# A change to a kernel

A Trainium2 kernel in raw Bass. Each change is traced through the code before it is run; then its result is given, and at the end why.

## The inputs

From the reference program:

~~~python
kernel_name = 'mk_macaron_d2_jaxref_r8_36fe85'
~~~

The reference program's inputs, by name, type and shape:

~~~text
L0_attn_x: float32 [8, 256, 128]
L0_attn_Wq: float32 [128, 128]
L0_attn_bq: float32 [128]
L0_attn_Wk: float32 [128, 128]
L0_attn_bk: float32 [128]
L0_attn_Wv: float32 [128, 128]
L0_attn_bv: float32 [128]
L0_attn_Wo: float32 [128, 128]
L0_attn_bo: float32 [128]
L0_attn_Wd: float32 [64, 64]
L0_attn_bd: float32 [64]
L0_attn_Wg: float32 [64, 128]
L0_attn_bg: float32 [64]
L0_attn_Wgp: float32 [128, 64]
L0_attn_bgp: float32 [128]
L0_ffn_gate_w: float32 [128, 8]
L0_ffn_dense_1_w: float32 [8, 512, 128]
L0_ffn_dense_1_b: float32 [8, 512]
L0_ffn_dense_2_w: float32 [8, 128, 256]
L0_ffn_dense_2_b: float32 [8, 128]
L1_attn_source_embedding: float32 [256, 128]
L1_attn_value_embedding: float32 [256, 128]
L1_attn_Wq: float32 [128, 1024]
L1_attn_bq: float32 [1024]
L1_attn_Wk: float32 [128, 1024]
L1_attn_bk: float32 [1024]
L1_attn_Wv: float32 [128, 1024]
L1_attn_bv: float32 [1024]
L1_attn_Wo: float32 [1024, 128]
L1_attn_bo: float32 [128]
L1_attn_ln_g: float32 [128]
L1_attn_ln_b: float32 [128]
L1_ffn_W1: float32 [8, 256, 128]
L1_ffn_b1: float32 [8, 256]
L1_ffn_W2: float32 [8, 128, 256]
L1_ffn_b2: float32 [8, 128]
L1_ffn_Wg: float32 [8, 128]
L1_ffn_bg: float32 [8]
~~~

## The kernel

This version passes the check below. Parts that the changes do not touch are left out, as marked.

~~~python
import itertools
from contextlib import ExitStack
import numpy as np
import concourse.bass as bass
from concourse import mybir
P = 128
F32 = mybir.dt.float32
BF16 = mybir.dt.bfloat16
U32 = mybir.dt.uint32
ALU = mybir.AluOpType
ACT = mybir.ActivationFunctionType
B, S, D = 8, 256, 128
T = B * S
NT = T // P
# ... lines 15 to 51 left out
def build(nc, packed, packed_b, x_in, out):
    ctx = ExitStack()
    with ctx:
# ... lines 55 to 101 left out
        lg, mx, dif, th = sb("lg", NT * E), sb("mx", NT * 8), sb("dif", NT), sb("th", NT)
# ... lines 103 to 161 left out
        R = sems("route", "stats mv veps rstd xn T xnT logits lg top ids dif th pwe pw O")
# ... lines 163 to 187 left out
        PLACE_PART = 3
        PLACES = 3 * PLACE_PART + 35
# ... lines 190 to 202 left out
        class Sorted:
            def __init__(self, i, parts, w0, order=(0, 1, 2)):
# ... lines 205 to 210 left out
                self.place0 = PLACES * i
# ... lines 212 to 233 left out
        D0 = Dense(0, Part(0, 0, 0, 3, 0), 0)
        S0 = Sorted(0, [Part(1 + n, 0, 1 + n, n, 1, 1, True, 0) for n in range(3)], E)
# ... lines 236 to 241 left out
        PARTS_ = sorted([u.m for u in (D0, D1, D2, D3)] + [m for g in (S0, S1, S2, S3) for m in g.parts], key=lambda m: m.q)
        for m in PARTS_:
            m.scattered = max([g.i + 1 for g in (S0, S1, S2, S3) if g.stage < m.stage and m.c in [n.c for n in g.parts]], default=0)
# ... lines 245 to 253 left out
        def pe_T(e, m):
            e.wait_ge(R["xn"], m.q + 1)
            after(e, R["xnT"], m.q)
            for t in range(CT):
                i = e.transpose(m.T[:, t * P:t * P + P], xnS[:, m.tile(t)], cst("ident"))
            i.then_inc(R["T"], 1)
        def pe_logits(e, m):
            e.wait_ge(R["xnT"], m.q + 1)
            after(e, R["lg"], m.q)
# ... lines 263 to 267 left out
        def pe_rank_part(e, m):
            b, lo = m.rank, m.slot * CT * E
            e.wait_ge(R["O"], 3 * m.g.i + m.n + 1)
            e.wait_ge(R["lg"], m.q + 1)
            e.matmul(b[:, 0:CT * E], upto[:, :], O[:, lo:lo + CT * E], start=True, stop=False)
            for t in range(1, CT):
                e.matmul(b[:, t * E:CT * E], ones16[:, :], O[:, lo:lo + (CT - t) * E], start=False, stop=t == CT - 1)
            for t in range(CT):
                i = e.matmul(b[:, CT * E:CT * E + E], ones16[:, :], O[:, lo + t * E:lo + t * E + E], start=t == 0, stop=t == CT - 1)
            i.then_inc(M["rank"], 1)
# ... lines 278 to 314 left out
            i.then_inc(F["y"], 1)
        def pe_dense(e, u, beside, start=0):
            for j in range(start, 2 * E + 2):
                if j < 2 * E:
                    pe_dense_first(e, u, j)
                if j % 2 and j >= 3:
                    pe_dense_second(e, u, (j - 3) // 2)
                beside(e, j)
        def pe_block_T(e, g, n):
            b = g.first + n
            e.wait_ge(s_xl[b % XSLOTS], 16 * (b // XSLOTS + 1))
            after(e, M["bTe"], b)
            for t in range(tiles(n)):
                i = e.transpose(g.T[:, t * P:t * P + P], xb[b % XSLOTS][:, t * P:t * P + P], cst("ident"))
            i.then_inc(M["bT"], 1)
        def pe_block_first(e, g, n):
            b = g.first + n
            w = ws[(g.w0 + n) % SLOTS]
            e.wait_ge(M["bTe"], b + 1)
            loaded(e, g.w0 + n)
            after(e, M["hb"], b - 1)
            for s in range(2 if g.glu else 1):
                for a in range(2):
                    f = (2 * a + s) * P if g.glu else a * P
                    i = e.matmul(g.hid(b, s, a)[:, 0:width(n)], w[:, f:f + P], xbT[b % 2][:, 0:width(n)], start=True, stop=True)
                i.then_inc(M["h"], 1 if g.glu else 2)
        def pe_block_second(e, g, n):
            b = g.first + n
            w = W[g.k]["w2"]
            e.wait_ge(M["hb"], b + 1)
            after(e, M["ye"], b - 1)
            if n < 2 and g is not S1:
                e.wait_ge(F["x"], g.xs)
            for t in range(tiles(n)):
                for a in range(2):
                    i = e.matmul(bank[2 + b % 2][:, t * P:t * P + P], hbM[:, half(b)][:, a * width(n) + t * P:a * width(n) + t * P + P],
                                 ws[(g.w0 + n) % SLOTS][:, w + a * D:w + a * D + D], start=a == 0, stop=a == 1)
            i.then_inc(M["y"], 1)
        def pe_blocks(e, g, beside, start=-AHEAD_T):
            for n in range(start, NBLK):
                if n + AHEAD_T < NBLK:
                    pe_block_T(e, g, n + AHEAD_T)
                if 0 <= n + AHEAD_F < NBLK:
                    pe_block_first(e, g, n + AHEAD_F)
                if n >= 0:
                    pe_block_second(e, g, n)
                    beside(e, n)
        def pe_beside_d0(e, j):
            p1, p2, p3 = S0.parts
            if j == 0:
                pe_logits(e, D0.m)
# ... lines 366 to 385 stand in the diff
                e.wait_ge(M["off"], p3.nth)
                pe_combT(e, D0)
            elif j == 11:
                pe_b2(e, D0)
        def pe_a0_T(e, b):
            e.wait_ge(A["xn"], b + 1)
            after(e, A["gate"], b)
            values_read(e, sum(a <= 8 * (b - 1) for a in VALUES_A0))
            for t in range(2):
                i = e.transpose(bank[0][:, t * P:t * P + P], xn[:, t * P:t * P + P], cst("ident"))
            i.then_inc(A["T"], 1)
        def pe_a0_q(e, b):
            e.wait_ge(A["xT"], b + 1)
            for n in range(2):
                i = e.matmul(bank[0][:, n * S:n * S + S], cst("a0_wq", n * P, n * P + P), axT[:, :], start=True, stop=True)
            i.then_inc(A["q"], 1)
        def pe_a0_k(e, b):
            e.wait_ge(A["qe"], b + 1)
            for n in range(2):
                i = e.matmul(bank[0][:, n * S:n * S + S], cst("a0_wk", n * P, n * P + P), axT[:, :], start=True, stop=True)
            i.then_inc(A["k"], 1)
        def pe_a0_V(e, b):
            e.wait_ge(A["ke"], b + 1)
            for t in range(2):
                e.matmul(bank[0][:, t * P:t * P + P], axT[:, t * P:t * P + P], cst("a0_wv"), start=True, stop=True)
            e.matmul(bank[0][0:64, S:S + 1], cst("a0_wg"), xsum[:, :], start=True, stop=True).then_inc(A["V"], 1)
        def pe_a0_gp(e, b):
            e.wait_ge(A["Ve"], b + 1)
            e.matmul(bank[0][:, 0:1], cst("a0_wgp", rows=slice(0, 64)), gsm[:, 1:2], start=True, stop=True).then_inc(A["gp"], 1)
        LEAD, S_FIRST = 3, 5
        def scores(a):
            return a + min(a, LEAD)
        def searched(n):
            k = n - S_FIRST - 2
            return min(5 * max(min(k, 4), 0) + 3 * max(k - 4, 0), LEAD * TK)
        def ahead(n):
            k = n - S_FIRST
            return (k // 2, k % 2) if 0 <= k < 2 * LEAD else None
        def pe_a0_S(e, a):
            p, n, qt = a // 8 % 2, a % 4 // 2, a // 4 % 2
            if a % 8 == 0:
                e.wait_ge(A["ke"], a // 8 + 1)
            after(e, A["c"], scores(a))
            for j in range(2):
                r = slice(32 * (a % 2 * 2 + j), 32 * (a % 2 * 2 + j) + DH0)
                i = e.matmul(bank[4 + j][:, 0:S], qT[p][r, n * S + qt * P:n * S + qt * P + P],
                             kT[p][r, n * S:n * S + S], start=True, stop=True)
            i.then_inc(A["S"], 1)
        def pe_a0_S1(e, a, j):
            e.wait_ge(A["ke"], 1)
            after(e, A["c"], 2 * a + j)
# ... lines 437 to 511 left out
        def pe_a0(e):
            for a in range(8 * B):
# ... lines 514 to 516 left out
                if b > 0 and r == 3:
                    if b in (3, 5):
                        e.wait_ge(R["lg"], S1.parts[b // 4].q + 1)
# ... lines 520 to 526 left out
                if a in T_A0:
# ... lines 528 to 531 left out
                    pe_T(e, S1.parts[T_A0[a]])
                elif a in LOGITS_A0:
                    pe_logits(e, S1.parts[LOGITS_A0[a]])
                if a in RANK_A0:
                    if RANK_A0[a] < 2:
                        e.wait_ge(A["x"], a // 8 - 1)
                    pe_rank_part(e, S1.parts[RANK_A0[a]])
# ... lines 539 to 666 left out
        def pe_a1_step(e, p):
# ... lines 668 to 673 left out
            elif p in RANK_A1:
                e.wait_ge(C["ln"], FB + p + 3)
                pe_rank_part(e, S3.parts[RANK_A1[p]])
# ... lines 677 to 700 left out
            if p in T_A1:
                pe_a1_free6(e, FB + p + 5)
                pe_T(e, S3.parts[T_A1[p]])
            if p in LOGITS_A1:
                e.wait_ge(R["lg"], S3.parts[LOGITS_A1[p]].q + 1)
# ... lines 706 to 709 left out
        def pe_beside_s1(e, n):
# ... lines 711 to 714 left out
            elif n == 6:
                pe_T(e, D1.m)
            elif n == 8:
                pe_logits(e, D1.m)
            elif n == 11:
                e.wait_ge(R["lg"], D1.m.q + 1)
# ... lines 721 to 725 left out
        def pe_beside_d1(e, j):
            p1 = S2.parts[0]
            if j == 11:
                pe_T(e, p1)
            elif j == 12:
                pe_logits(e, p1)
            elif j == 14:
                pe_rank_part(e, p1)
            elif j == 16:
                pe_values(e, VALUES_D1[j])
            elif j == 17:
                e.wait_ge(F["b2x"], D1.i + 1)
                pe_T(e, D2.m)
                pe_values(e, VALUES_D1[j])
                pe_logits(e, D2.m)
        def pe_beside_d2(e, j):
            p1, p2, p3 = S2.parts
            if j == 3:
                values_read(e, 8)
                pe_T(e, p2)
            elif j == 4:
                pe_logits(e, p2)
            elif j == 5:
                pe_rank_part(e, p2)
            elif j == 6:
                e.wait_ge(R["lg"], D2.m.q + 1)
                pe_T(e, p3)
            elif j == 7:
                pe_logits(e, p3)
            elif j == 9:
                e.wait_ge(M["off"], p2.nth)
                pe_rank_part(e, p3)
            elif j == 10:
                e.wait_ge(R["lg"], p3.q + 1)
# ... lines 760 to 771 left out
        def pe_beside_s3(e, n):
            if n == 6:
                e.wait_ge(C["acc"], 2 * H1 * NC)
                pe_T(e, D3.m)
            elif n == 8:
                pe_logits(e, D3.m)
            elif n == 12:
                e.wait_ge(R["lg"], D3.m.q + 1)
# ... lines 780 to 784 left out
        def tensor_program(e):
# ... lines 786 to 789 left out
            pe_T(e, D0.m)
            pe_dense(e, D0, pe_beside_d0)
            pe_blocks(e, S0, pe_beside_s0)
# ... lines 793 to 813 left out
        def act_xn(e, m):
            e.wait_ge(R["rstd"], m.q + 1)
            after(e, s_sc, 16 * 2 * GT * m.scattered)
            r = rstdM[m.q % 4]
            for t in range(CT):
                i = e.activation(xnS[:, m.tile(t)], x[:, m.tile(t)], ACT.Identity, bias=r[:, CT + t:CT + t + 1], scale=r[:, t:t + 1])
            i.then_inc(R["xn"], 1)
# ... lines 821 to 829 left out
        def act_dense_first(e, u, j):
            x_, a = j // 2, j % 2
            n = u.j0 + j
            w, b1 = (b1p, 4 * x_) if u is D0 else (ws[(u.w0 + x_) % SLOTS], W[u.k]["b1"])
# ... lines 834 to 850 left out
                beside(e, j)
        def act_block_T(e, g, n):
            b = g.first + n
            e.wait_ge(M["bT"], b + 1)
            after(e, M["h"], 2 * b - 2)
            e.activation(xbT[b % 2][:, 0:width(n)], g.T[:, 0:width(n)], ACT.Copy).then_inc(M["bTe"], 1)
        def act_block_first(e, g, n):
            b = g.first + n
            w, b1 = ws[(g.w0 + n) % SLOTS], W[g.k]["b1"]
            if g.glu:
                after(e, M["hb"], b - 1)
                for s in range(2):
                    e.wait_ge(M["h"], 2 * b + s + 1)
                    for a in range(2):
                        to = (sgM, vbM)[s][:, half(b)][:, a * width(n):(a + 1) * width(n)]
                        bias = w[:, b1 + 2 * a + s:b1 + 2 * a + s + 1]
                        if s == 0:
                            i = e.activation(to, g.hid(b, s, a)[:, 0:width(n)], ACT.Silu, bias=bias, scale=ALPHA)
                        else:
                            i = e.activation(to, g.hid(b, s, a)[:, 0:width(n)], ACT.Identity, bias=bias)
                i.then_inc(M["sg"], 1)
            else:
                e.wait_ge(M["h"], 2 * b + 2)
                after(e, M["y"], b - 1)
                for a in range(2):
                    i = e.activation(hbM[:, half(b)][:, a * width(n):(a + 1) * width(n)], g.hid(b, 0, a)[:, 0:width(n)], ACT.Relu,
                                     bias=w[:, b1 + a:b1 + a + 1])
                i.then_inc(M["hb"], 1)
        def act_block_store(e, g, n):
            b = g.first + n
            e.wait_ge(M["ye"], b + 1)
            if n == 0:
                after(e, M["x"], GT * g.i)
            e.dma_start(ys[y_rows(n), :].rearrange("(p t) d -> p (t d)", p=P),
                        ysb[b % YSLOTS][:, 0:width(n)]).then_inc(s_ys[b % YSLOTS], 16)
        def act_blocks(e, g, beside):
            for n in range(-AHEAD_T, NBLK + 1):
                if n + AHEAD_T < NBLK:
                    act_block_T(e, g, n + AHEAD_T)
                if 0 <= n + AHEAD_F < NBLK:
                    act_block_first(e, g, n + AHEAD_F)
                if 0 <= n - 1 < NBLK:
                    act_block_store(e, g, n - 1)
                if 0 <= n < NBLK:
                    beside(e, n)
        def act_beside_d0(e, j):
            p1, p2, p3 = S0.parts
            if j == 0:
                act_xnT(e, p1)
            elif j == 1:
                act_th(e, D0.m)
# ... lines 902 to 914 stand in the diff
        def act_a0_xT(e, b):
            e.wait_ge(A["T"], b + 1)
            e.activation(axT[:, :], bank[0][:, 0:S], ACT.Copy, accum_out=xsum[:, :]).then_inc(A["xT"], 1)
        def act_a0_qe(e, b):
            e.wait_ge(A["q"], b + 1)
            for n in range(2):
                i = e.activation(qT[b % 2][:, n * S:n * S + S], bank[0][:, n * S:n * S + S], ACT.Identity, bias=cst("a0_bq", n, n + 1))
            i.then_inc(A["qe"], 1)
        def act_a0_ke(e, b):
            e.wait_ge(A["k"], b + 1)
            for n in range(2):
                i = e.activation(kT[b % 2][:, n * S:n * S + S], bank[0][:, n * S:n * S + S], ACT.Identity, bias=cst("a0_bk", n, n + 1))
            i.then_inc(A["ke"], 1)
        def act_a0_xn(e, b):
            e.wait_ge(A["nmr"], 2 * b + 2)
            after(e, A["T"], b)
            for t in range(2):
                i = e.activation(xn[:, t * P:t * P + P], x[:, b * S + t * P:b * S + t * P + P], ACT.Identity,
                                 bias=rstd[:, 2 + t:3 + t], scale=rstd[:, t:t + 1])
            i.then_inc(A["xn"], 1)
        def act_a0_th(e, b):
            e.wait_ge(A["V"], b + 1)
            e.activation(gsm[:, 0:1], bank[0][0:64, S:S + 1], ACT.Tanh, bias=bgh[:, 0:1], scale=0.5 / S).then_inc(A["th"], 1)
        def act_a0_Ve(e, b):
            after(e, A["PV"], (b - 1) * 8)
            for t in range(2):
                e.activation(V0[b % 2][:, :].rearrange("p (t h d) -> p t h d", t=2, h=H0)[:, t, :, 0:DH0],
                             bank[0][:, t * P:t * P + P].rearrange("p (h d) -> p h d", h=H0), ACT.Copy)
            e.wait_ge(A["th"], b + 1)
            e.activation(gsm[:, 1:2], gsm[:, 0:1], ACT.Identity, bias=bgh[:, 1:2], scale=0.5).then_inc(A["Ve"], 1)
        def act_a0_gate(e, b):
            e.wait_ge(A["gp"], b + 1)
            g = gate[b % 2]
            e.activation(g[:, 0:1], bank[0][:, 0:1], ACT.Identity, bias=cst("a0_bgp"))
            e.activation(g[:, 1:2], bank[0][:, 0:1], ACT.Identity, bias=gateb[:, 0:1], scale=-1.0)
            e.activation(g[:, 2:3], bank[0][:, 0:1], ACT.Identity, bias=gateb[:, 1:2], scale=cst("a0_bd")).then_inc(A["gate"], 1)
        def act_a0_wo1(e, b):
            e.wait_ge(A["gate"], b + 1)
            after(e, A["o"], b)
            e.activation(wo1, cst("a0_wo"), ACT.Copy, scale=gate[b % 2][:, 1:2]).then_inc(A["wo1"], 1)
        def act_a0_mixt(e, b):
            e.wait_ge(A["ds"], b + 1)
            e.wait_ge(A["gate"], b + 1)
            after(e, A["o"], b)
            g = gate[b % 2]
            e.activation(mixt, ebank(b)[:, 0:S], ACT.Identity, bias=g[:, 2:3], scale=g[:, 0:1]).then_inc(A["mixt"], 1)
        def act_a0_c(e, a):
            e.wait_ge(A["S"], scores(a) + 1)
            after(e, A["p"], a - 3)
            for j in range(2):
                i = e.activation(sS[:, (a % 4 * 2 + j) * S:(a % 4 * 2 + j + 1) * S], bank[4 + j][:, 0:S], ACT.Copy)
# ... lines 966 to 1009 left out
        def act_a0(e):
            for a in range(8 * B):
# ... lines 1012 to 1041 left out
                if a in NORM_A0:
                    act_xn(e, S1.parts[NORM_A0[a]])
# ... lines 1044 to 1097 left out
        def act_a1_step(e, p):
# ... lines 1099 to 1108 left out
            if p == LATE_XN:
                act_xn(e, S3.parts[2])
# ... lines 1111 to 1118 left out
            if p in STATS_A1:
                act_xn(e, S3.parts[STATS_A1[p]])
        def act_beside_s1(e, n):
            if n == 0:
                act_a0_mixt(e, B - 1)
            elif n == 4:
                act_xn(e, D1.m)
# ... lines 1126 to 1133 left out
        def act_beside_d1(e, j):
            p1 = S2.parts[0]
            if j == 10:
                act_xn(e, p1)
            elif j == 11:
                act_xnT(e, p1)
            elif j == 12:
                act_th(e, p1)
            elif j == 15:
                act_xn(e, D2.m)
# ... lines 1144 to 1146 left out
        def act_beside_d2(e, j):
            p1, p2, p3 = S2.parts
            if j == 1:
                act_xn(e, p2)
            elif j == 2:
                act_xnT(e, p2)
                act_th(e, D2.m)
            elif j == 5:
                act_xn(e, p3)
            if j in VALUES_D2:
                act_values(e, VALUES_D2[j])
            if j == 4:
                act_th(e, p2)
            elif j == 6:
                act_xnT(e, p3)
            elif j == 8:
                act_th(e, p3)
# ... lines 1164 to 1172 left out
        def act_beside_s3(e, n):
            if n == 4:
                act_xn(e, D3.m)
# ... lines 1176 to 1183 left out
        def scalar_program(e):
            e.preload_act_table_set("silu_and_others")
            e.wait_ge(s_setup, 1)
            act_xnT(e, D0.m)
            act_xn(e, S0.parts[0])
            act_dense(e, D0, act_beside_d0)
            act_blocks(e, S0, act_beside_s0)
# ... lines 1191 to 1242 left out
        def top2_steps(e, m):
            q1 = m.q + 1
            l = m.of(lg, E)
            e.wait_ge(R["logits"], q1)
            if m.glu:
                e.tensor_copy(l, m.of(m.logits, E)).then_inc(R["lg"], 1)
            else:
                e.wait_ge(s_tab["m1"], 16 * 6)
                e.tensor_tensor(three(l, E), three(m.of(m.logits, E), E), rows_of(gbr[:, :], CT, E), ALU.add).then_inc(R["lg"], 1)
            yield
            e.wait_ge(R["lg"], q1)
# ... lines 1254 to 1266 left out
        def dve_top2(e, m):
            for _ in top2_steps(e, m):
                pass
        def choice_steps(e, m):
            q1 = m.q + 1
            e.wait_ge(R["top"], 2 * m.q + 2)
            ids = three(m.of(midx, 8), 8)
            for j in range(2):
                i = e.tensor_copy(m.of(idf, 1, j), ids[:, :, j])
            i.then_inc(R["ids"], 1)
            yield
            e.wait_ge(R["ids"], 2 * m.q + 1)
            for j in range(2):
                i = e.tensor_tensor(three(m.of(eq, E, j), E), rows_of(cst("iota", 0, E), CT, E), bc(m.of(idf, 1, j), CT, E),
                                         ALU.is_equal)
            i.then_inc(R["ids"], 1)
            yield
            if m.g:
                e.wait_ge(R["ids"], 2 * m.q + 2)
                after(e, M["rank"], m.nth - 3)
                e.tensor_tensor(m.of(O, E), m.of(eq, E, 0), m.of(eq, E, 1), ALU.add).then_inc(R["O"], 1)
            yield
            e.wait_ge(R["th"], q1)
            w = pw[m.g.p if m.g else 0]
            if m.by_tanh:
                f = 0.25 / ALPHA if m.glu else 0.25
                e.tensor_scalar(m.of(w), m.of(th), f, f, ALU.mult, ALU.add)
                e.tensor_scalar(m.of(w, 1, 1), m.of(th), -f, f, ALU.mult, ALU.add).then_inc(R["pw"], 1)
            else:
                e.tensor_scalar(th1[:, :], m.of(th), 1.0, 2.0 * (ALPHA if m.glu else 1.0), ALU.add, ALU.mult).then_inc(R["pwe"], 1)
                e.wait_ge(R["pwe"], 2 * m.exps + 1)
                e.reciprocal(m.of(w), th1[:, :]).then_inc(R["pwe"], 1)
                e.wait_ge(R["pwe"], 2 * m.exps + 2)
                e.tensor_tensor(m.of(w, 1, 1), m.of(w), m.of(th), ALU.mult).then_inc(R["pw"], 1)
        def dve_choice(e, m):
            for _ in choice_steps(e, m):
                pass
# ... lines 1304 to 1332 left out
        def dve_place_part(e, m):
            for _ in place_part_steps(e, m):
                pass
# ... lines 1336 to 1481 left out
        def dve_dense(e, u, beside):
            for j in range(2 * E + 4):
                if j < 2 * E:
                    dve_dense_h(e, u, j)
                if j % 2 and j >= 5:
                    dve_dense_x(e, u, (j - 5) // 2)
                beside(e, j)
# ... lines 1489 to 1515 left out
                e.wait_ge(s_g[t % GY], 32 * (g.i * (2 if t % GY < GT - GY else 1) + t // GY + 1))
                e.scalar_tensor_tensor(out=x[:, g.tile(m)], in0=yg[:, y:y + D], scalar=pw[g.p][:, m:m + 1],
                                       in1=x[:, g.tile(m)], op0=ALU.mult, op1=ALU.add).then_inc(M["xa"], 1)
            for t in ts:
                y, m = t % GY * 2 * D + D, g.order[t]
                yield
                e.wait_ge(M["xa"], GT * g.i + t + 1)
                e.scalar_tensor_tensor(out=x[:, g.tile(m)], in0=yg[:, y:y + D],
                                       scalar=pw[g.p][:, NT + m:NT + m + 1], in1=x[:, g.tile(m)],
                                       op0=ALU.mult, op1=ALU.add).then_inc(M["x"], 1)
        def dve_combine(e, g, ts):
            for _ in combine_steps(e, g, ts):
                pass
        def dve_setup(e):
            e.memset(mhalf[:, :], -0.5).then_inc(s_mhalf, 1)
            e.memset(ones16[:, :], 1.0)
            e.memset(bigs[:, E:E + 1], 0.0)
            e.wait_ge(s_ld[0], 16)
            b1 = cst("m0_b1").rearrange("p (u s) -> p u s", s=2)
            to = b1p[:, :].rearrange("p (u s) -> p u s", s=2)
            e.tensor_scalar(to[:, :, 0], b1[:, :, 0], ALPHA, None, ALU.mult)
            e.tensor_scalar(to[:, :, 1], b1[:, :, 1], 1.0, None, ALU.add)
            e.tensor_scalar(b2s["m0"][:, :], cst("m0_b2", rows=slice(0, E)), ALPHA, None, ALU.mult).then_inc(s_setup, 1)
            e.tensor_copy(jrow[:, 0:E], cst("iota", 0, E)).then_inc(s_set, 1)
            n = E
            for k in range(4):
                e.wait_ge(s_set, k + 1)
                e.tensor_scalar(jrow[:, n:2 * n], jrow[:, 0:n], float(n), None, ALU.add).then_inc(s_set, 1)
                n *= 2
            e.wait_ge(s_set, 5)
            iota = cst("iota", 0, E * E)
            e.tensor_tensor(jt[:, :], jrow[:, 0:E * E], iota, ALU.subtract).then_inc(s_set, 1)
            e.wait_ge(s_set, 6)
            e.scalar_tensor_tensor(out=lower[:, :], in0=iota, scalar=float(E), in1=jt[:, :], op0=ALU.mult, op1=ALU.is_lt)
            e.wait_ge(s_row, 1)
            e.tensor_scalar(offs[:, 0:E], cst("iota", 0, E), float(CAP), None, ALU.mult)
            e.tensor_scalar(upto[:, :], jrow[:, :], bank[0][:, 0:1], None, ALU.is_gt).then_inc(s_setup, 1)
        def dve_late(e):
            e.wait_ge(s_ld[2], 16)
            for v in V0:
                e.memset(v[:, DH0::DH0 + 1], 1.0)
            e.memset(VO[:, D::W1], 1.0)
            e.memset(same[:, :], 0.0).then_inc(s_set, 1)
            e.wait_ge(s_set, 7)
            for o in range(2):
                e.memset(same[64 * o:64 * o + 64, 64 * o:64 * o + 64], 1.0)
            e.tensor_scalar(bgh[:, 0:1], cst("a0_bg", rows=slice(0, 64)), 0.5, None, ALU.mult)
            e.memset(bgh[:, 1:2], 0.5)
            e.tensor_scalar(cst("a0_bo"), cst("a0_bo"), 1.0 / P, None, ALU.mult)
            e.tensor_scalar(gateb[:, 0:1], cst("a0_bgp"), -1.0, 1.0, ALU.mult, ALU.add)
            e.tensor_tensor(gateb[:, 1:2], cst("a0_bgp"), cst("a0_bd"), ALU.mult).then_inc(s_late_done, 1)
# ... lines 1567 to 1599 stand in the diff
            if b < 2:
                e.wait_ge(F["x"], E)
            else:
                e.wait_ge(M["x"], 2 * (b - 1))
            for t in range(2):
                i = e.bn_stats(stats[:, 6 * t:6 * t + 6], x[:, b * S + t * P:b * S + t * P + P])
            i.then_inc(A["stats"], 1)
            yield
            e.wait_ge(A["stats"], b + 1)
            for t in range(2):
                i = e.bn_aggr(mv[:, 2 * t:2 * t + 2], stats[:, 6 * t:6 * t + 6])
            i.then_inc(A["mv"], 1)
        def dve_a0_norm(e, b):
            for _ in a0_norm_steps(e, b):
                pass
        def dve_a0_topk(e, a, i0=0, i1=TK):
            for i in range(i0, i1):
                r, n = i // 4, i % 2
                s = sS[:, a % 4 * 2 * S + n * S:a % 4 * 2 * S + n * S + S] if r == 0 else wk[:, n * S:n * S + S]
                m = (a % 4 * 2 + n) * 8 * ROUNDS + 8 * r
                if i == 0:
                    e.wait_ge(A["c"], scores(a + 1))
                if i >= 2:
                    e.wait_ge(A["tk"], a * TK + i - 1)
                if i % 4 < 2:
                    e.max(m8s[:, m:m + 8], s).then_inc(A["tk"], 1)
                else:
                    e.match_replace(wk[:, n * S:n * S + S], m8s[:, m:m + 8], s, -3.0e38).then_inc(A["tk"], 1)
        def a0_nrm_steps(e, b, g):
            W = DH0 + 1
            o = bank[2 + g][:, 0:H0 * W].rearrange("p (h d) -> p h d", h=H0)
            e.wait_ge(A["PV"], b * 8 + (g + 1) * 4)
            after(e, A["aT"], b)
            e.reciprocal(rden[:, :], o[:, :, DH0]).then_inc(A["den"], 1)
            yield
            e.wait_ge(A["den"], 2 * b + g + 1)
            e.tensor_tensor(attn[:, g * P:g * P + P].rearrange("p (h d) -> p h d", h=H0), o[:, :, 0:DH0],
                            rden[:, :].unsqueeze(2).to_broadcast([P, H0, DH0]), ALU.mult).then_inc(A["nrm"], 1)
        def dve_a0_nrm(e, b, g):
            for _ in a0_nrm_steps(e, b, g):
                pass
        def dve_a0_x(e, b):
            e.wait_ge(A["o"], b + 1)
            e.tensor_tensor(x[:, b * S:b * S + S], ebank(b)[:, 0:S], x[:, b * S:b * S + S], ALU.add).then_inc(A["x"], 1)
        def any_select(e, a):
            m = m8s[:, a % 4 * 16 * ROUNDS:(a % 4 + 1) * 16 * ROUNDS].rearrange("p (n k) -> p n k", n=2)
            e.wait_ge(A["tk"], a * TK + TK)
            after(e, A["p"], a)
            for n in range(2):
                s = a % 4 * 2 * S + n * S
                i = e.tensor_scalar(msk[:, n * S:n * S + S], sS[:, s:s + S], m[:, n, TOPK - 1:TOPK], None, ALU.is_ge)
# ... lines 1651 to 1656 left out
        def dve_beside_s0(e, n, posg0):
# ... lines 1658 to 1660 left out
            some(posg0, 4)
# ... lines 1662 to 1666 left out
        def a0_steps(e, a, map1):
# ... lines 1668 to 1674 left out
            if a - 1 in COMBINE_A0:
                t = COMBINE_A0[a - 1]
                yield from combine_steps(e, S0, range(t, t + 1))
            if a - 1 in TOP_A0:
                yield from top2_steps(e, S1.parts[TOP_A0[a - 1]])
            if a - 1 in CHOICE_A0:
                yield from choice_steps(e, S1.parts[CHOICE_A0[a - 1]])
# ... lines 1682 to 1796 left out
        def a1_steps(e, p, ends):
# ... lines 1798 to 1800 left out
            if p in CHOICE_A1:
                for k, _ in enumerate(choice_steps(e, S3.parts[CHOICE_A1[p]])):
# ... lines 1803 to 1844 left out
        def dve_beside_s1(e, n, posg1):
            some(posg1, 2)
# ... lines 1847 to 1849 left out
            elif n == 8:
                dve_top2(e, D1.m)
            elif n == 10:
                dve_choice(e, D1.m)
# ... lines 1854 to 1857 left out
        def dve_beside_d1(e, j):
            p1, p2, p3 = S2.parts
            if j == 12:
                dve_top2(e, p1)
            elif j == 13:
                dve_stats(e, D2.m)
            elif j == 14:
                dve_place_part(e, p1)
            if j in COMBINE_D1:
                dve_combine(e, S1, COMBINE_D1[j])
            if j == 8:
                dve_stats(e, p1)
            elif j == 12:
                dve_choice(e, p1)
            elif j == 15:
                dve_stats(e, p2)
        def dve_beside_d2(e, j, map2):
            p1, p2, p3 = S2.parts
            if j == 0:
                dve_stats(e, p3)
                dve_top2(e, D2.m)
            elif j == 2:
                dve_choice(e, D2.m)
            elif j == 3:
                dve_top2(e, p2)
                dve_comb(e, D2)
            elif j == 4:
                dve_choice(e, p2)
                dve_place_part(e, p2)
            elif j == 7:
                dve_top2(e, p3)
            elif j == 8:
                dve_choice(e, p3)
            elif j == 9:
                dve_place_part(e, p3)
            elif j == 12:
                dve_b2(e, D2)
            if j >= 9:
                some(map2, 5)
        def dve_beside_s2(e, n, posg2):
            if n >= 11:
                some(posg2, 3)
            if 1 <= n < FB + 3:
                dve_a1_key(e, n - 1)
            if n == 1:
                dve_a1_norm(e, 0)
            elif n == NBLK - 8:
                dve_a1_xn(e, 0)
            elif n >= NBLK - 4 and n < NBLK - 1:
                dve_a1_step(e, n - NBLK)
        def dve_beside_s3(e, n, posg3):
            if n >= 3:
                some(posg3, 2)
            if n == 0:
                dve_a1_tail(e, NC - 1)
            elif n == 1:
                dve_a1_end(e, NC - 1)
            elif n == 2:
                dve_stats(e, D3.m)
            elif n == 8:
                dve_top2(e, D3.m)
            elif n == 10:
                dve_choice(e, D3.m)
                dve_comb(e, D3)
            elif n == 15:
                dve_b2(e, D3)
        COMBINE_D3 = {7: (0,), 9: (1,), 11: (2, 3), 13: (4,), 15: (5,), 17: (6, 7), 19: (8, 9, 10, 11)}
        def dve_beside_d3(e, j):
            if j in COMBINE_D3:
                for t in COMBINE_D3[j]:
                    dve_combine(e, S3, (t,))
        def vector_program(e):
            dve_setup(e)
            dve_stats(e, D0.m)
# ... lines 1932 to 1938 stand in the diff
            posg1 = posg_steps(e, S1)
            dve_blocks(e, S1, lambda e, n: dve_beside_s1(e, n, posg1))
            dve_dense(e, D1, dve_beside_d1)
            map2 = map_steps(e, S2)
            dve_dense(e, D2, lambda e, j: dve_beside_d2(e, j, map2))
            posg2 = posg_steps(e, S2)
            dve_blocks(e, S2, lambda e, n: dve_beside_s2(e, n, posg2))
            ends = map_steps(e, S3)
            for p in range(-1, PAIRS):
                dve_a1_step(e, p, ends)
            for _ in ends:
                pass
            posg3 = posg_steps(e, S3)
            dve_blocks(e, S3, lambda e, n: dve_beside_s3(e, n, posg3))
            dve_dense(e, D3, dve_beside_d3)
        def pool_rstd(e, m):
            r = rstdM[m.q % 4]
            e.wait_ge(R["mv"], m.q + 1)
            e.tensor_tensor(r[:, 0:CT], r[:, CT:], mhalf[:, :], ALU.pow).then_inc(R["veps"], 1)
            e.wait_ge(R["veps"], m.q + 1)
            e.tensor_tensor(r[:, CT:], mvM[m.q % 4][:, 0:2 * CT:2], r[:, 0:CT], ALU.mult).then_inc(R["rstd"], 1)
        def at(pos_, t, k):
            return bass.IndirectOffsetOnAxis(ap=pos_[:, k * GT + t:k * GT + t + 1], axis=0)
        def pool_scatter(e, g, lo=0, hi=2 * GT, beat=None):
            if lo == 0:
                after(e, M["bT"], NBLK * g.i)
            for i in range(lo, hi):
                t, k = i // 2, i % 2
                if g is S0 and t % CT == 0 and k == 0:
                    e.wait_ge(s_fill[t // CT], 16 if t // CT < 2 else 32)
                e.wait_ge(M["posu"], g.parts[t // CT].nth_posu)
                if beat and k == 0:
                    beat(e, t)
                e.indirect_dma_start(xsc[:, :], at(posu[g.p], t, k), xnS[:, g.tile(t)], None).then_inc(s_sc, 16)
        def pool_gather(e, g, lo=0, hi=2 * GT, beat=None):
            if lo == 0:
                e.wait_ge(M["posu"], g.posg_done())
                for n in range(YSLOTS):
                    e.wait_ge(s_ys[n], 16 * ((g.first + NBLK + YSLOTS - 1 - n) // YSLOTS))
            for i in range(lo, hi):
                t, k = i // 2, i % 2
                if k == 0:
                    after(e, M["x"], GT * g.i + max(t - GY + 1, 0))
                    if beat:
                        beat(e, t)
                y = (t % GY * 2 + k) * D
                e.indirect_dma_start(yg[:, y:y + D], None, ys[:, :], at(posg[g.p], g.order[t], k)).then_inc(s_g[t % GY], 16)
        def pool_a0_rstd(e, b):
            e.wait_ge(A["mv"], b + 1)
            e.tensor_scalar(rstd[:, CT:CT + 2], mv[:, 1:4:2], LN_EPS, None, ALU.add).then_inc(A["veps"], 1)
# ... lines 1989 to 1999 left out
        def pool_a0(e):
            for a in range(8 * B):
# ... lines 2002 to 2011 left out
                elif a <= 2:
                    pool_gather(e, S0, 2 * a - 2, 2 * a)
                elif a <= 2 * GT - 2:
                    pool_gather(e, S0, a + 1, a + 2)
# ... lines 2016 to 2044 left out
        def gpsimd_program(e):
            e.memset(qn[:, 0:ZEROS], 0.0).then_inc(s_zero, 1)
            e.wait_ge(s_mhalf, 1)
            for m in [D0.m] + S0.parts:
                pool_rstd(e, m)
            pool_scatter(e, S0)
# ... lines 2051 to 2087 left out
        def load_w(e, k, load, row):
            n = load - SLOTS
            for g in (S0, S1, S2, S3):
                if 0 <= n - g.w0 < NBLK:
                    e.wait_ge(M["ye"], g.first + n - g.w0 + 1)
            for u in (D0, D1, D2, D3):
                if 0 <= n - u.w0 < E:
                    e.wait_ge(F["y"], u.x0 + n - u.w0 + 1)
            e.dma_start(ws[load % SLOTS][:, 0:W[k]["all"]], tab[k][row, :]).then_inc(s_wl[load % SLOTS], 16)
        def registers(table, g, lo, hi, top):
            return nc.values_load_multi_w_load_instructions(
                table[g.p][0:1, lo:hi], engines=[mybir.EngineType.SP], min_val=0, max_val=top,
                skip_runtime_bounds_check_because="computed on the chip below this bound for any routing")[1]
        def load_x_block(e, g, n, rows):
            b = g.first + n
            after(e, M["bT"], b - XSLOTS + 1)
            e.dma_start(xb[b % XSLOTS][:, 0:width(n)], rows.rearrange("(p t) d -> p (t d)", p=P)).then_inc(s_xl[b % XSLOTS], 16)
        FIRST_X = 4
        def sync_blocks(e, g):
            e.wait_ge(M["map"], 2 * g.i + 1)
            expert = registers(emap, g, 0, NBLK, (E - 1) * P)
            e.wait_ge(M["map"], 2 * g.i + 2)
            big_at = registers(rmap, g, 0, BIG, ROWS - BS)
            small_at = registers(rmap, g, BIG, NBLK, ROWS - P)
            def rows(n):
                return xsc[bass.ds((big_at if is_big(n) else small_at)[nth(n)], width(n)), :]
            def expert_of(n):
                return expert[nth(n) if is_big(n) else BIG + nth(n)]
            if g is S3:
                e.wait_ge(s_sc, 16 * 2 * GT * (g.i + 1))
            for n in range(NBLK):
                if g is S3:
                    load_x_block(e, g, n, rows(n))
                load_w(e, g.k, g.w0 + n, bass.ds(expert_of(n), P))
                if g is S3:
                    continue
                if n == FIRST_X - 1:
                    e.wait_ge(s_sc, 16 * 2 * GT * (g.i + 1))
                    for k in range(FIRST_X):
                        load_x_block(e, g, k, rows(k))
                elif n >= FIRST_X:
                    load_x_block(e, g, n, rows(n))
        def sync_dense(e, u):
            for n in range(E):
                load_w(e, u.k, u.w0 + n, slice(n * P, n * P + P))
        @block.sync
        def _(e):
            e.dma_start(pk[0][:, :], packed[0]).then_inc(s_ld[0], 16)
            def load_x(n, a, b):
                e.dma_start(x[:, a * D:b * D].rearrange("p (t d) -> p t d", d=D), xv[:, a:b, :]).then_inc(s_x0[n], 16)
            def load_first(n):
                a = n * (N1 // 4)
                for k in range(2):
                    w = ws[D0.w0 + 2 * n + k]
                    e.dma_start(w[:, 0:512], packed[1][:, a + 512 * k:a + 512 * k + 512]).then_inc(s_wl[2 * n + k], 16)
                    e.dma_start(w[:, 512:768], packed[1][:, a + 1024 + 256 * k:a + 1280 + 256 * k]).then_inc(s_wl[2 * n + k], 16)
            load_x(0, 0, CT)
            load_first(0)
            load_x(1, CT, NT)
            for n in range(1, 4):
                load_first(n)
            e.wait_ge(s_zero, 1)
            areas = xsc[0:E * CAP, :].rearrange("(e c p r) d -> c p e (r d)", e=E, c=PARTS, p=P)
            def fill(c):
                e.dma_start(areas[c], qn[:, 0:CN].unsqueeze(1).to_broadcast([P, E, CN])).then_inc(s_fill[c], 16)
            fill(0)
            t0 = tab["m0"].rearrange("(e p) c -> p e c", p=P)
            for n in range(4):
                a = n * (N1 // 4)
                e.dma_start(t0[:, 2 * n:2 * n + 2, 0:512],
                            packed[1][:, a:a + 1024].rearrange("p (e c) -> p e c", e=2)).then_inc(s_tab["m0"], 16)
                e.dma_start(t0[:, 2 * n:2 * n + 2, 512:768],
                            packed[1][:, a + 1024:a + 1536].rearrange("p (e c) -> p e c", e=2)).then_inc(s_tab["m0"], 16)
            fill(1)
            fill(2)
            e.dma_start(xsc[E * CAP:ROWS, :].rearrange("(p r) d -> p (r d)", p=P), qn[:, 0:ZEROS]).then_inc(s_fill[2], 16)
            e.wait_ge(s_setup, 1)
            e.dma_start(b2d[:, :], b2s["m0"][:, :]).then_inc(s_b2d, 16)
            e.dma_start(t0[:, :, 896:900], b1p[:, :].rearrange("p (e c) -> p e c", e=E)).then_inc(s_tab["m0"], 16)
            e.wait_ge(s_b2d, 16)
            e.dma_start(t0[:, :, 768:896], b2d.unsqueeze(0).to_broadcast([P, E, D])).then_inc(s_tab["m0"], 16)
            e.wait_ge(s_tab["m0"], 16 * 10)
            e.dma_start(pk[2][:, :], packed[2]).then_inc(s_ld[2], 16)
            sync_blocks(e, S0)
            e.wait_ge(A["S"], scores(8))
            e.dma_start(pk[3][:, :], packed[3][:, 0:E]).then_inc(s_ld[3], 16)
            e.dma_start(pk[4][:, :], packed[4]).then_inc(s_ld[4], 16)
            lo, hi = PK4["a1_bv"]
            e.dma_start(bvc[:, :], packed[4][0:1, lo:hi].rearrange("o (f p) -> p (o f)", p=P),
                        allow_slow_non_contiguous=True).then_inc(s_ld[4], 16)
            e.wait_ge(A["S"], scores(30))
            t1 = tab["m1"].rearrange("(e p) c -> p e c", p=P)
            for name, a, b in (("m1_w1", 0, 256), ("m1_w2", 256, 512), ("m1_b1", 640, 642)):
                lo, hi = PK3[name]
                e.dma_start(t1[:, :, a:b], packed[3][:, lo:hi].rearrange("p (e c) -> p e c", e=E)).then_inc(s_tab["m1"], 16)
            lo, hi = PK3["m1_b2"]
            e.dma_start(t1[:, :, 512:640], packed[3][0:E, lo:hi].unsqueeze(0).to_broadcast([P, E, D])).then_inc(s_tab["m1"], 16)
            e.dma_start(b2s["m1"][:, :], packed[3][0:E, lo:hi]).then_inc(s_tab["m1"], 16)
            lo, hi = PK3["m1_gb"]
            e.dma_start(gbr[:, :], packed[3][0:E, lo:hi].rearrange("e o -> o e").to_broadcast([P, E]),
                        allow_slow_non_contiguous=True).then_inc(s_tab["m1"], 16)
            sync_blocks(e, S1)
            sync_dense(e, D1)
            e.wait_ge(s_tab["m1"], 16 * 6)
            sync_dense(e, D2)
            sync_blocks(e, S2)
            sync_blocks(e, S3)
            sync_dense(e, D3)
            def store(t, n):
                e.wait_ge(M["x"], GT * S3.i + t + n)
                a = S3.parts[t // CT].c * CT + t % CT
                e.dma_start(outv[:, a:a + n, :], x[:, a * P:(a + n) * P].rearrange("p (t d) -> p t d", d=D)).then_inc(s_out, 16)
            for t in range(0, 2 * CT, 2):
                store(t, 2)
            e.wait_ge(F["x"], 4 * E)
            a = D3.c * CT
            e.dma_start(outv[:, a:a + CT, :], x[:, chunk(D3.c)].rearrange("p (t d) -> p t d", d=D)).then_inc(s_out, 16)
            store(2 * CT, 2)
            store(2 * CT + 2, 1)
            store(2 * CT + 3, 1)
# ... lines 2208 to 2246 left out
    parts = {
        "ident": np.eye(P, dtype=np.float32), "iota": iota,
        "m0_gw": i[f0 + "gate_w"], "m0_gb": np.zeros((E, 1), np.float32),
        "m0_b1": i[f0 + "dense_1_b"].reshape(E, 2, P, 2).transpose(2, 0, 1, 3),
        "m0_b2": np.concatenate([i[f0 + "dense_2_b"]] * PARTS),
        "a0_wq": heads(i[a0 + "Wq"]), "a0_wk": heads(i[a0 + "Wk"]),
# ... lines 2253 to 2293 left out
~~~

## The check

Each version is built for the chip and then run in the instruction-level simulator with its race detector on. The run must end, and the outputs must be finite and agree with the reference within bounds. A version can fail by a data race, a semaphore race, a deadlock, NaN or inf, wrong values, a read of memory that it has not written, or a refusal by the build. The simulator fills memory that was never written with NaN and refuses most reads of bytes that still belong to an earlier tile.

## Change 1, to the kernel above

~~~diff
--- before.py
+++ after.py
@@ -366,20 +366,19 @@
                 pe_T(e, p1)
             elif j == 1:
                 pe_logits(e, p1)
-            elif j == 2:
-                e.wait_ge(R["lg"], p1.q + 1)
-                pe_T(e, p2)
             elif j == 3:
                 pe_rank_part(e, p1)
+                pe_T(e, p2)
+            elif j == 4:
                 pe_logits(e, p2)
-            elif j == 4:
+            elif j == 5:
                 e.wait_ge(R["lg"], p2.q + 1)
                 pe_T(e, p3)
-            elif j == 5:
+            elif j == 6:
                 e.wait_ge(M["off"], p1.nth)
                 pe_rank_part(e, p2)
                 pe_logits(e, p3)
-            elif j == 7:
+            elif j == 8:
                 e.wait_ge(M["off"], p2.nth)
                 pe_rank_part(e, p3)
             elif j == 10:
@@ -902,13 +901,13 @@
                 act_xn(e, p2)
             elif j == 2:
                 act_th(e, p1)
+                act_xn(e, p3)
+            elif j == 3:
                 act_xnT(e, p2)
-            elif j == 3:
-                act_xn(e, p3)
-            elif j == 4:
+            elif j == 5:
                 act_th(e, p2)
                 act_xnT(e, p3)
-            elif j == 6:
+            elif j == 7:
                 act_th(e, p3)
             elif j == 10:
                 act_combT(e, D0)
@@ -1567,33 +1566,35 @@
         def some(steps, n):
             for _ in range(n):
                 next(steps, None)
-        def dve_beside_d0(e, j, map0):
+        def dve_beside_d0(e, j, map0, choice1):
             p1, p2, p3 = S0.parts
             if j == 0:
                 dve_top2(e, D0.m)
                 dve_stats(e, p2)
             elif j == 1:
-                dve_choice(e, D0.m)
                 dve_top2(e, p1)
+                some(choice1, 3)
                 dve_stats(e, p3)
             elif j == 2:
-                dve_choice(e, p1)
+                dve_choice(e, D0.m)
+                dve_place_part(e, p1)
             elif j == 3:
-                dve_place_part(e, p1)
-                dve_top2(e, p2)
+                some(choice1, 2)
             elif j == 4:
                 dve_comb(e, D0)
+                dve_top2(e, p2)
+            elif j == 5:
                 dve_choice(e, p2)
-            elif j == 5:
+            elif j == 6:
                 dve_place_part(e, p2)
                 dve_top2(e, p3)
-            elif j == 6:
+            elif j == 7:
                 dve_choice(e, p3)
-            elif j == 7:
+            elif j == 8:
                 dve_place_part(e, p3)
             elif j == 12:
                 dve_b2(e, D0)
-            if j >= 8:
+            if j >= 9:
                 some(map0, 4)
         TK = 2 * (2 * ROUNDS - 1)
         def a0_norm_steps(e, b):
@@ -1932,7 +1933,8 @@
             dve_xn(e, D0.m)
             dve_stats(e, S0.parts[0])
             map0 = map_steps(e, S0)
-            dve_dense(e, D0, lambda e, j: dve_beside_d0(e, j, map0))
+            choice1 = choice_steps(e, S0.parts[0])
+            dve_dense(e, D0, lambda e, j: dve_beside_d0(e, j, map0, choice1))
             posg0 = posg_steps(e, S0)
             dve_blocks(e, S0, lambda e, n: dve_beside_s0(e, n, posg0))
             dve_a0(e)
~~~

### Trace

1. The diff, hunk by hunk.
- `pe_beside_d0`: `pe_T(p2)` moves from j=2 to j=3, behind `pe_rank_part(p1)`. Its `wait_ge(R["lg"], p1.q + 1)` is dropped. Later steps slip by one. Touches `m.T`, `m.logits`, `m.rank`, R["lg"], R["O"], M["off"].
- `act_beside_d0`: `act_xn(p3)` moves up to j=2. `act_xnT(p2)` moves to j=3, `act_th(p2)` and `act_xnT(p3)` to 5, `act_th(p3)` to 7. Touches `xnS`, `rstdM`, `th`, R["xn"].
- `dve_beside_d0`: p1's choice becomes generator `choice1`, three steps at j=1 and two at j=3. `dve_choice(D0.m)` moves to j=2, `dve_place_part(p1)` from 3 to 2, the rest one later, `map0` from j=9. Touches `idf`, `eq`, `O`, `pw`, R["ids"], R["top"], R["pw"].
- `vector_program`: creates `choice1`.

2. Numbering. `Part(0, 0, 0, 3, 0)` and `Part(1 + n, 0, 1 + n, n, ...)` give D0.m q=0 and p1, p2, p3 q=1, 2, 3. The class is left out, but the issue order of the passing code agrees. The R semaphores are counters whose targets assume that parts increment in q order.

3. Dropped PE wait. Is the PSUM that `pe_T(p2)` writes still read by p1's logits copy? `pe_rank_part` opens with `e.wait_ge(R["lg"], m.q + 1)`, which is 2 for p1 and now stands directly before `pe_T(p2)`. The lost wait is restored there. Whether `p2.T` shares a bank with `p1.rank`, which `dve_place_part(p1)` reads, rests on lines left out.

4. R["ids"] in the passing order. `choice_steps` increments twice: after the `idf` copies and after the `eq` compares. It waits `2 * m.q + 1` before `eq` and, if `m.g`, `2 * m.q + 2` before `O`.
- D0.m at j=1: 0→1, wait 1, →2.
- p1 at j=2: →3, wait 3, →4, wait 4, `O`.
Each target is met by the part's own increment, because D0.m's two came first.

5. R["ids"] in the new order, DVE stream.
- j=0: `dve_top2(D0.m)`, `dve_stats(p2)`. The printed part of `top2_steps` does not touch R["ids"]; `dve_stats` is left out. Lines 1254 to 1266 are left out too, but step 4 accounts for the full count with two increments per part, so "ids" stands at 0.
- j=1: `dve_top2(p1)`, then `some(choice1, 3)`.
- First `next`: `e.wait_ge(R["top"], 2 * m.q + 2)` needs 4. Both top2 calls precede it, two increments each by the same formula, so 4 is reached. The `idf` copies run and `i.then_inc(R["ids"], 1)` gives 1.
- Second `next`: `e.wait_ge(R["ids"], 2 * m.q + 1)` needs 3. The value is 1.

6. Who could raise "ids" from 1 to 3? The only printed increments are the two in `choice_steps`, on the vector engine. `dve_choice(e, D0.m)` now stands at j=2, behind the blocked wait in the same stream. The Trainium skill, page "PSUM — Partial Sum Buffer", states that the VectorE queue is strict FIFO, and raw Bass emits this stream as written. The diff changes neither `choice_steps` nor the part numbering. D0.m's two increments can never be issued, and the wait for 3 cannot be met on any schedule.

7. Could q be such that the swap is harmless? In the passing code D0.m's choice ran first and needed `2q + 1` after a single increment, so q=0. p1 ran second; its waits could be met only with 2q+2 ≤ 4. With q=0 it would collide with D0.m in the sorted `PARTS_` and in `pe_T`'s `R["xn"]` wait, and the constructor passes `1 + n`. So q=1, and the target of 3 holds. `some` uses `next(steps, None)`, which emits the wait during the second call, so the generator does not skip it.

8. Spread of the stall.
- PE at j=3 waits in `pe_rank_part(p1)` on `R["O"] >= 3 * 0 + 0 + 1`, whose increment lies in `choice1`'s third step.
- GpSimd `pool_rstd(p3)` waits `R["mv"] >= 4`, from `dve_stats(p3)` behind the stall.
- ACT `act_xn(p3)` at j=2 waits `R["rstd"] >= 4`.
- Sync stops at `wait_ge(M["map"], 1)` in `sync_blocks(S0)`.
All five streams halt.

9. Does anything fail before the stall? DVE up to that point runs what it ran before, minus D0.m's choice, plus p1's `idf` copies. These read `midx` of p1, ordered by `R["top"] >= 4`, and write p1's slice `m.of(idf, 1, j)` for the first time. `dve_top2(p1)` waits `R["logits"] >= 2` and no longer follows `dve_choice(D0.m)`. Its buffers are addressed per part through `m.of`, and D0.m's choice, the reader it might overtake, never runs. The `dif` step feeding `act_th` is left out. ACT j=0, j=1 and PE j=0, j=1 are unchanged. `act_th(p1)` at j=2 depends on `dve_top2(p1)`, which completes. No printed access ahead of the stall is unordered.

10. Remaining places, had the stall not been met.
- D0.m's wait for "ids" ≥ 1 at j=2 would be met by p1's increments, leaving `eq` unordered with its own `idf` copies. That is a race, but it is unreachable.
- R["pw"]: D0.m increments at j=2, p1 at j=3 (`some(choice1, 2)` runs the last segment and exhausts the generator), so q order is kept.
- `dve_place_part(p1)` sits at DVE j=2 while its producer `pe_rank_part(p1)` sits at PE j=3. PE's dense steps there need DVE's `dve_dense_h` of earlier j; those waits are left out, so a second cycle is neither shown nor excluded.
- `map0`: j runs to `2 * E + 3` = 19 with E=8 (four `load_first` calls of two experts). The new start gives 11 × 4 = 44 steps against 48. `map_steps` is left out, so whether 44 suffice is open.
- No new buffer, operand or instruction kind appears, and semaphore totals are unchanged, so the build has nothing new to refuse.

11. Weighing. The first fault is the wait `R["ids"] >= 3` in `choice1`'s second step at DVE j=1, with the counter at 1 and its only other source queued behind it. It is certain on every schedule. The D0.m race and the open points of steps 3 and 10 lie past it. The forecast is a deadlock early in D0.

Verdict before the run: it deadlocks (chance of passing: 2 in 100).

### Result

The version deadlocked.

~~~text
DeadlockException: Deadlock detected!
simulate(): machine quiescent with 23 timeline(s) still parked — deadlock:
  core 0 I-112: parked on SemWait { wait: SyncWait { sync_type: semaphore, id: 140, ant_name: Some("moe_map"), wait_mode: sem_ge_imm, wait_value: Some(1), wait_reg: None }, receive_overhead_ns: 0 }
  core 0 I-11507: parked on SemWait { wait: SyncWait { sync_type: semaphore, id: 135, ant_name: Some("route_O"), wait_mode: sem_ge_imm, wait_value: Some(1), wait_reg: None }, receive_overhead_ns: 12 }
  core 0 I-1483: parked on SemWait { wait: SyncWait { sync_type: semaphore, id: 121, ant_name: Some("route_mv"), wait_mode: sem_ge_imm, wait_value: Some(4), wait_reg: None }, receive_overhead_ns: 35 }
  core 0 I-3144: parked on SemWait { wait: SyncWait { sync_type: semaphore, id: 123, ant_name: Some("route_rstd"), wait_mode: sem_ge_imm, wait_value: Some(4), wait_reg: None }, receive_overhead_ns: 8 }
  core 0 I-6323: parked on SemWait { wait: SyncWait { sync_type: semaphore, id: 130, ant_name: Some("route_ids"), wait_mode: sem_ge_imm, wait_value: Some(3), wait_reg: None }, receive_overhead_ns: 7 }
[cut]
~~~

## Trying a fix

Steps 5 and 6 found this. I-6323, parked on `route_ids` for 3, is the second step of `choice1` (q=1), with the counter at 1. The repair has to issue `dve_choice(e, D0.m)` before `some(choice1, 3)`; its passing place before `dve_top2(e, p1)` does so.

~~~diff
--- before.py
+++ after.py
@@ -1573,9 +1573,9 @@
                 dve_stats(e, p2)
             elif j == 1:
+                dve_choice(e, D0.m)
                 dve_top2(e, p1)
                 some(choice1, 3)
                 dve_stats(e, p3)
             elif j == 2:
-                dve_choice(e, D0.m)
                 dve_place_part(e, p1)
             elif j == 3:
~~~

D0.m brings `ids` to 2, so p1's steps meet 3 and 4, and `O` frees `pe_rank_part(p1)`. `act_th(D0.m)` at ACT j=1 serves the earlier choice as before. Left-out lines carry the risk: bank sharing between `p2.T` and p1's rank, the waits between PE j=3 and `dve_place_part(p1)` at DVE j=2, and `map0` with 44 steps instead of 48. The first two look likely sound; the third is open. Chance of passing: 77 in 100.

The patched version passed the check.

The pass confirms that D0.m's choice, issued first, lets the count reach p1's targets. It also bears out, in the simulator only, the forecast's two guesses that rested on left-out lines, the bank sharing and the waits around `dve_place_part(e, p1)`. `map0`'s 44 steps, which the forecast left open, did not fail either; the patched version was not run on a chip. The patch cures the fault, adds no wait, and gives up only the change's move of `dve_choice(e, D0.m)` to j=2.

## Why change 1 failed

The targets in `choice_steps` are absolute counts computed from `m.q`, and each part adds two, so parts must increment R["ids"] in q order. Before the change, `dve_choice(e, D0.m)` stood ahead of every p1 choice step in the same vector stream.

A chip would hang too (not run): the Trainium skill, "PSUM — Partial Sum Buffer", states that the VectorE queue is strict FIFO.

The trace in hindsight. Two details of the trace are false. Step 3 says that `pe_rank_part` opens with the R["lg"] wait; it opens with the R["O"] wait, and the R["lg"] wait comes second, still ahead of `pe_T(e, p2)`. Step 1 moves all later calls by one, but `dve_comb(e, D0)` stays at j=4, `dve_b2(e, D0)` at j=12 and the PE steps of j=10 and j=11 where they were. Steps 5 and 6 decided the case, and the message bears them out, as it does q=1 and the four further waits of step 8.

Step 5's starting count and two R["top"] increments per part, and step 2's numbering, rested on left-out lines; the run agrees with them.

The patched version lacks step 10's D0.m race, since D0.m again increments first. It keeps `dve_place_part(e, p1)` at j=2 and `map0` from j=9, so those doubts close in the simulator only. Step 3's bank question did not fail there either.

To carry over. When a change reorders calls on one engine that share a counting semaphore with targets computed from a part's index (`2 * m.q + 1`), recount the value at each wait in the new issue order. Check that every increment the target assumes is issued before the wait, and that no other part's increment can stand in for one of them.
